# Transformer layer with relative-position attention, cross-attention and routed expert feed-forward

A Trainium2 kernel in raw Bass, and a series of changes to it. Each change is traced through the code, then its result is given.

The kernel runs in stages, each with its own buffers, semaphores and one instruction stream per engine. In `stage_attention` the tensor engine fills two PSUM tensors `mx` with 64 score units per head, the vector engine reduces each unit to partial row maxima in `pieces`, and `mx_done` and `mx_taken` pass each bank back and forth. `stage_rows` works through 8 turns of 4 slots: the sync engine loads `cin` and `xin`, the vector engine splits `cin` into `ch` and `cl`, and the tensor engine multiplies both by the output weights. Residual sums, normalisation and cross-attention over 77 context rows follow in the same turn. Within a stage the engines hand over through counting semaphores, several of which start at a nonzero value so that the first turn finds its buffers free.

## The inputs

The reference program's inputs, by name, type and shape:

~~~text
x: float32 [2, 2048, 512]
ctx_1024: float32 [2, 77, 512]
L0_attn_Wq: float32 [512, 512]
L0_attn_bq: float32 [512]
L0_attn_Wk: float32 [512, 512]
L0_attn_bk: float32 [512]
L0_attn_Wv: float32 [512, 512]
L0_attn_bv: float32 [512]
L0_attn_Wo: float32 [512, 512]
L0_attn_bo: float32 [512]
L0_attn_et_gate: float32 [1, 1, 1]
L0_attn_is_gate: float32 [1, 1, 1]
L0_attn_time_bias: float32 [1, 1, 250]
L0_xattn_Wq: float32 [512, 512]
L0_xattn_bq: float32 [512]
L0_xattn_Wk: float32 [512, 512]
L0_xattn_bk: float32 [512]
L0_xattn_Wv: float32 [512, 512]
L0_xattn_bv: float32 [512]
L0_ffn_scores: float32 [2048, 8]
L0_ffn_expert_weights: float32 [2048, 2]
L0_ffn_expert_indices: int32 [2048, 2]
L0_ffn_w1: float32 [8, 512, 2048]
L0_ffn_w2: float32 [8, 2048, 512]
L0_ffn_bias: float32 [512]
~~~

## The kernel

This version passes the check below. Parts that the changes do not touch are left out, as marked.

~~~python
from contextlib import ExitStack
import concourse.bass as bass
from concourse import mybir
F32 = mybir.dt.float32
F32R = mybir.dt.float32r
I32 = mybir.dt.int32
ALU = mybir.AluOpType
ACT = mybir.ActivationFunctionType
AX = mybir.AxisListType
P = 128
B, T, D = 2, 2048, 512
H = 16
HD = D // H
NROW = B * T
KD = D // P
NB = T // P
NH = B * H
TB_LEN = 250
TB_MID = TB_LEN // 2
EPS = 1e-5
QSCALE = 1.0 / float(HD) ** 0.5
XSCALE = 1.0 / float(D) ** 0.5
LC = 77
NE, FF = 8, 2048
FC = FF // P
NTOK = 2048
TOPK = 2
NCOL = NTOK // P * TOPK
NTILE = (NTOK * TOPK) // P + NE - 1
NSTEP = NB - 2
ROW_STEP = 3 * HD
ROW_SHIFT = ROW_STEP + 2 * NSTEP
ROWS = ROW_SHIFT + 2
BAND = 3 * P
G = 4
GT = G * P
NG = NROW // GT
# ... lines 38 to 41 left out
def stage_setup(nc, d, m):
    with ExitStack() as c:
        def sb(name, shape, dt=F32):
            return c.enter_context(nc.sbuf_tensor(name, shape, dt))
        def sem(name):
            return c.enter_context(nc.semaphore(name))
# ... lines 48 to 93 left out
        pt = [c.enter_context(nc.psum_tensor(f"pt{i}", [P, 512], F32)) for i in range(4)]
        pr = c.enter_context(nc.psum_tensor("pr", [P, 512], F32))
        pq = c.enter_context(nc.psum_tensor("pq", [P, 512], F32))
# ... lines 97 to 115 left out
        V_EXT, V_OH, V_POS = 9, 15, 33
# ... lines 117 to 154 left out
        def _(pool):
# ... lines 156 to 174 left out
            for col in range(NCOL):
                pool.indirect_dma_start(m.perm_d, bass.IndirectOffsetOnAxis(m.pos[:, col:col + 1], 0),
                                        toki[:, col:col + 1], None).then_inc(perm_out, 16)
        @block.scalar
        def _(act):
# ... lines 180 to 205 left out
        def _(dve):
# ... lines 207 to 210 left out
            dve.wait_ge(eneg_done, 1)
            dve.tensor_scalar(epl[:], eneg[:], 1.0, None, ALU.add).then_inc(v, 1)
            dve.wait_ge(v, 4)
            dve.reciprocal(sig[:], epl[:]).then_inc(v, 1)
# ... lines 215 to 220 left out
            dve.tensor_scalar(ext[:, first + TB_LEN:512], ext[:, first + TB_LEN:512],
                              trow[:, TB_LEN - 1:TB_LEN], None, ALU.add).then_inc(v, 2)
            dve.tensor_tensor(dstep[:], tbl[:], tb0[:], ALU.subtract).then_inc(v, 1)
            dve.tensor_scalar(m.c0[:], tb0[:], sig[:, 0:1], gates[:, 1:2], ALU.mult, ALU.add)
# ... lines 225 to 232 left out
            for e in range(NE):
                ins = dve.tensor_scalar(oh[:, e, :], ef[:], float(e), None, ALU.is_equal)
            ins.then_inc(v, 1)
            n = 0
# ... lines 237 to 246 left out
            for i in range(5):
# ... lines 248 to 251 left out
                src, step = sc[i], 2 * step
            dve.tensor_scalar(cntf[:], src[:, :, NCOL - 1], float(P - 1), None, ALU.add).then_inc(v, 1)
            dve.wait_ge(v, 22)
            dve.tensor_copy(cnti[:], cntf[:]).then_inc(v, 1)
            dve.wait_ge(v, 23)
            dve.tensor_scalar(cntj[:], cnti[:], 7, 7, ALU.arith_shift_right, ALU.arith_shift_left).then_inc(v, 1)
            dve.wait_ge(v, 24)
            dve.tensor_scalar(pad[:], cntj[:], float(P), None, ALU.max).then_inc(v, 1)
            dve.wait_ge(v, 25)
            src, step = pad, 1
# ... lines 262 to 284 left out
            dve.tensor_copy(m.texp[:], tacc[1][:])
            dve.tensor_scalar(m.efirst[:], base[0:1, :], 1.0 / P, None, ALU.mult).then_inc(v, 1)
            dve.wait_ge(v, 34)
            dve.tensor_scalar(m.tslot[:], m.texp[:], 1, None, ALU.bitwise_and).then_inc(v, 1)
            for b in range(B):
                dve.wait_ge(xt, 7 + b + 1)
                dve.tensor_tensor(m.vx[:, b, :], pt[2 + b][0:LC, :], xbv[0:LC, :], ALU.add).then_inc(v, 1)
            dve.tensor_copy(m.ident_r[:], m.ident[:])
            dve.tensor_scalar(m.bqs[:], m.bq[:], QSCALE, None, ALU.mult)
            dve.wait_ge(tab_turned, 1)
            dve.tensor_copy(m.t1[:], pq[:, 0:BAND]).then_inc(v, 1)
# ... lines 296 to 357 left out
def stage_project(nc, d, m):
    xr = d["x"].rearrange("b (n t p) c -> (b n) p t c", t=G, p=P)
    with ExitStack() as c:
        def sb(name, shape, dt=F32):
            return c.enter_context(nc.sbuf_tensor(name, shape, dt))
        def sem(name):
            return c.enter_context(nc.semaphore(name))
# ... lines 365 to 370 left out
        pt = [c.enter_context(nc.psum_tensor(f"ptp{i}", [P, GT], F32)) for i in range(KD)]
        pm = [c.enter_context(nc.psum_tensor(f"pmp{i}", [P, GT], F32)) for i in range(4)]
# ... lines 373 to 384 left out
        NQK = 2 * KD
        NMM = NQK + G
        LAST = NG - 2
        @block.sync
        def _(sp):
            for j in range(2):
                sp.sem_inc(part_out[j], 32)
                sp.dma_start(xg[j][:], xr[j]).then_inc(x_in[j], 16)
            def group(n, par, more):
                if more:
                    sp.wait_ge(x_turned, KD * (n + 1))
                    sp.dma_start(xg[par][:], xr[n + 2]).then_inc(x_in[par], 16)
                for j in range(NQK):
                    sp.wait_ge(ql_done, NQK * n + j + 1 + 2)
                    dst = (m.q_d, m.k_d)[j // KD]
                    rows = slice((j % KD) * P, (j % KD + 1) * P)
                    sp.dma_start(dst[0, n, rows, :], qh[j % 2][:].bitcast(F32)).then_inc(part_out[j % 2], 16)
                    sp.dma_start(dst[1, n, rows, :], ql[j % 2][:].bitcast(F32)).then_inc(part_out[j % 2], 16)
            with sp.Fori(0, LAST // 2) as i:
                for par in range(2):
                    group(2 * i + par, par, True)
            for n in range(LAST, NG):
                group(n, n % 2, False)
            for j in range(2):
                sp.wait_ge(part_out[j], 32 * (NQK // 2 * NG + 1))
        @block.scalar
        def _(act):
            def turn(n, par):
                act.wait_ge(x_read, n + 1)
                for k in range(KD):
                    act.wait_ge(x_turned, KD * n + k + 1)
                    act.copy(xh[par][:, k, :], pt[k][:]).then_inc(xh_done, 1)
            def scale(n):
                for j in range(NQK):
                    act.wait_ge(mm_done, (NMM - 1) * n + j + 1)
                    act.wait_ge(ql_done, NQK * n + j + 1)
                    bias = (m.bqs if j < KD else m.bk)[:, j % KD:j % KD + 1]
                    act.activation(qf[j % 2][:], pm[j % 4][:], ACT.Identity, bias=bias,
                                   scale=QSCALE if j < KD else 1.0).then_inc(qf_done, 1)
            turn(0, 0)
            with act.Fori(0, LAST // 2) as i:
                for par in range(2):
                    turn(2 * i + par + 1, 1 - par)
                    scale(2 * i + par)
            turn(NG - 1, 1)
            scale(NG - 2)
            scale(NG - 1)
        @block.vector
        def _(dve):
            dve.sem_inc(ql_done, 2)
            dve.sem_inc(v_done, G)
            def turn(n, par):
                for k in range(KD):
# ... lines 438 to 463 left out
        def _(pe):
            pe.sem_inc(x_read, 2)
            def turn(n, par, uses):
                pe.wait_ge(x_in[par], 16 * uses)
                for k in range(KD):
                    if not isinstance(n, int) or n > 0:
                        pe.wait_ge(xl_done, KD * (n - 1) + k + 1)
                    for t in range(G):
# ... lines 472 to 499 left out
def band_cols(blk, lo, hi):
    a, b = max(lo, P * (blk - 1)), min(hi, P * (blk + 2))
    return (a, b, a - P * (blk - 1)) if a < b else None
def max_pieces(qb, kc):
    lo, hi = 512 * kc, 512 * (kc + 1)
    band = band_cols(qb, lo, hi)
    if band is None:
        return [(0, 512, None)]
    a, b, f = band
    out = [(0, a - lo, None)] if a > lo else []
    out.append((a - lo, b - lo, f))
    return out + ([(b - lo, 512, None)] if b < hi else [])
NPIECE = 8
MAX_UNITS = NB * 4
PER_STEP = 5
def stage_stack_rows(nc, d, m):
    with ExitStack() as c:
        def sb(name, shape, dt=F32):
            return c.enter_context(nc.sbuf_tensor(name, shape, dt))
# ... lines 519 to 523 left out
        shaped = c.enter_context(nc.semaphore("shaped"))
        rows_made = c.enter_context(nc.semaphore("rows_made"))
        rows_in = c.enter_context(nc.semaphore("rows_in"))
        block = c.enter_context(nc.Block())
        @block.gpsimd
        def _(pool):
            pool.memset(hot[:], 1.0).then_inc(shaped, 1)
            pool.memset(far[:], 1.0).then_inc(shaped, 1)
            pool.wait_ge(shaped, 2)
            pool.affine_select(out=hot[:], in_=hot[:], compare_op=ALU.is_ge, fill=0.0, base=0,
                               pattern=[[1, T]], channel_multiplier=-P).then_inc(shaped, 1)
            pool.affine_select(out=far[:], in_=far[:], compare_op=ALU.is_ge, fill=0.0, base=-2 * P,
                               pattern=[[1, T]], channel_multiplier=-P).then_inc(shaped, 1)
            pool.wait_ge(shaped, 4)
            pool.affine_select(out=hot[:], in_=hot[:], compare_op=ALU.is_gt, fill=0.0, base=P,
                               pattern=[[-1, T]], channel_multiplier=P).then_inc(shaped, 1)
        @block.vector
        def _(dve):
            dve.memset(one[:].bitcast(F32), 1.0)
            dve.wait_ge(shaped, 5)
            dve.tensor_copy(hot_r[:], hot[:])
            dve.tensor_scalar(far_r[0][:], far[:], m.dhi[0:NSTEP, :].bitcast(F32), None, ALU.mult)
            dve.tensor_scalar(far_r[1][:], far[:], m.dlo[0:NSTEP, :], None, ALU.mult).then_inc(rows_made, 1)
        @block.sync
        def _(sp):
            sp.wait_ge(rows_made, 1)
            for u in range(4):
                for i in range(2):
                    lo = ROW_STEP + i * NSTEP
                    sp.dma_start(m.qst[u][lo:lo + NSTEP, :].bitcast(F32), hot_r[:].bitcast(F32)).then_inc(rows_in, 16)
                    sp.dma_start(m.kst[u][lo:lo + NSTEP, :].bitcast(F32), far_r[i][:].bitcast(F32)).then_inc(rows_in, 16)
                for n in range(T // 512):
                    sp.dma_start(m.kst[u][ROW_SHIFT:ROWS, n * 512:(n + 1) * 512].bitcast(F32),
                                 one[:].bitcast(F32)).then_inc(rows_in, 16)
            sp.wait_ge(rows_in, 16 * 32)
def stage_attention(nc, d, m):
    with ExitStack() as c:
        def sb(name, shape, dt=F32):
            return c.enter_context(nc.sbuf_tensor(name, shape, dt))
        def sem(name):
            return c.enter_context(nc.semaphore(name))
# ... lines 565 to 580 left out
        st = [c.enter_context(nc.psum_tensor(f"st{i}", [P, 1024], F32)) for i in range(2)]
        mx = [c.enter_context(nc.psum_tensor(f"mx{i}", [P, 512], F32)) for i in range(2)]
        acc = c.enter_context(nc.psum_tensor("acc", [P, 512], F32))
        den = c.enter_context(nc.psum_tensor("den", [P, 512], F32))
# ... lines 585 to 589 left out
        pv_done = sem("pv_done")
        acc_taken = sem("acc_taken")
        mx_done = [sem(f"mx_done{i}") for i in range(2)]
        mx_taken = [sem(f"mx_taken{i}") for i in range(2)]
        m_chain = sem("m_chain")
        shift_done = sem("shift_done")
# ... lines 596 to 601 left out
        CTX_INC = 16 * 16
        LOOPS = NH // 4 - 1
        USES = (MAX_UNITS // 2 + 1, MAX_UNITS // 2)
# ... lines 605 to 611 left out
        def _(sp):
# ... lines 613 to 620 left out
            for i in range(2):
                sp.sem_inc(ctx_out[i], 16)
            sp.wait_ge(mx_taken[0], USES[0] + 1)
            sp.dma_start(m.qst[0][ROW_SHIFT:ROW_SHIFT + 1, :].bitcast(F32), sh_hi[:].bitcast(F32)).then_inc(shift_in, 16)
            sp.dma_start(m.qst[0][ROW_SHIFT + 1:ROWS, :].bitcast(F32), sh_lo[:].bitcast(F32)).then_inc(shift_in, 16)
            def head(hh, i, u, last):
                if not last:
                    sp.wait_ge(mx_taken[0], USES[0] * (hh + 2) + 1)
                    nxt = m.qst[(u + 1) % 4]
                    sp.dma_start(nxt[ROW_SHIFT:ROW_SHIFT + 1, :].bitcast(F32), sh_hi[:].bitcast(F32)).then_inc(shift_in, 16)
                    sp.dma_start(nxt[ROW_SHIFT + 1:ROWS, :].bitcast(F32), sh_lo[:].bitcast(F32)).then_inc(shift_in, 16)
                if not isinstance(hh, int):
                    sp.wait_ge(s_done[1], NB * (hh + 1))
                    load_stacks(i * 2 + (u // B + 2), u % B, u)
# ... lines 635 to 644 left out
        def _(pool):
            pool.sem_inc(norm_done, 1)
            def copy_v(h, batch, par):
                src = m.v[:, batch * NB:(batch + 1) * NB, :].rearrange("p b (h e) -> p b h e", e=HD)
                pool.tensor_copy(vh[par][:], src[:, :, h, :]).then_inc(v_copied, 1)
            copy_v(0, 0, 0)
            def head(hh, i, u, last):
                if not last:
                    pool.wait_ge(acc_taken, hh + 1)
                    nu = u + 1
                    copy_v(i * 2 + nu // B, nu % B, nu % 2)
                pool.wait_ge(rec_done, hh + 1)
                pool.wait_ge(ctx_out[u % 2], CTX_INC * (i * 2 + u // 2) + 16)
                out = cxo[u % 2][:].rearrange("p j i -> p i j")
                pool.tensor_tensor(out, acc_s[:].rearrange("p (i j) -> p i j", j=16),
                                   rec_s[:].rearrange("p (i j) -> p i j", j=16), ALU.mult).then_inc(norm_done, 1)
            four_heads(pool, head)
        @block.scalar
        def _(act):
            for i in range(2):
                act.sem_inc(e_done[i], 1)
            def head(hh, i, u, last):
                for kb in range(NB):
                    act.wait_ge(pv_done, NB * hh + kb + 1)
                    for half in range(2):
                        act.wait_ge(s_done[half], NB * hh + kb + 1)
                        act.activation(prob[kb % 2][:, half * 1024:(half + 1) * 1024], st[half][:],
                                       ACT.Exp).then_inc(e_done[half], 1)
            four_heads(act, head)
        @block.vector
        def _(dve):
            for i in range(2):
                dve.sem_inc(mx_taken[i], 1)
            dve.memset(pieces[:], -3.0e38).then_inc(acc_taken, 1)
            dve.wait_ge(acc_taken, 1)
            def maxima(hh):
                slot = [0] * NB
                n_band = 0
                for unit in range(MAX_UNITS):
                    qb, kc, bank = unit // 4, unit % 4, unit % 2
                    dve.wait_ge(mx_done[bank], MAX_UNITS // 2 * hh + unit // 2 + 1)
                    cuts = max_pieces(qb, kc)
                    for a, b, f in cuts:
                        out = pieces[:, qb, slot[qb]:slot[qb] + 1]
                        slot[qb] += 1
                        if f is None:
                            ins = dve.tensor_reduce(out, mx[bank][:, a:b], AX.X, ALU.max)
                        else:
                            dve.wait_ge(mx_taken[bank], USES[bank] * hh + unit // 2 + 1)
                            dve.wait_ge(acc_taken, 1)
                            ins = dve.tensor_tensor_reduce(junk[bank][:, 0:b - a], mx[bank][:, a:b],
                                                           m.t1[:, f:f + b - a], 1.0, -3.0e38, ALU.add, ALU.max, out)
                    ins.then_inc(mx_taken[bank], 1)
                assert max(slot) <= NPIECE
                for bank in range(2):
                    dve.wait_ge(mx_taken[bank], USES[bank] * hh + MAX_UNITS // 2 + 1)
                dve.tensor_reduce(mq[:], pieces[:], AX.X, ALU.max).then_inc(m_chain, 1)
                dve.wait_ge(m_chain, 2 * hh + 1)
                dve.tensor_scalar(mfull[:], mq[:], m.c0[:, 0:1], None, ALU.add).then_inc(m_chain, 1)
                dve.wait_ge(m_chain, 2 * hh + 2)
                dve.tensor_scalar(shift[:], mfull[:], -1.0, m.c0[:, 0:1], ALU.mult, ALU.add).then_inc(shift_done, 1)
                dve.wait_ge(turned, hh + 1)
                if not isinstance(hh, int) or hh > 0:
                    dve.wait_ge(shift_in, 32 * hh)
                dve.tensor_copy(sh_hi[:], mx[0][0:NB, 0:P]).then_inc(sh_own, 1)
                dve.wait_ge(sh_own, hh + 1)
                dve.tensor_tensor(sh_lo[:], mx[0][0:NB, 0:P], sh_hi[:].bitcast(F32), ALU.subtract).then_inc(mx_taken[0], 1)
            def take(hh):
                dve.wait_ge(pv_done, NB * (hh + 1) + 2)
                dve.wait_ge(norm_done, hh + 1)
                dve.tensor_copy(acc_s[:], acc[:])
                dve.tensor_copy(sum_s[:], den[:]).then_inc(acc_taken, 1)
                dve.wait_ge(acc_taken, hh + 2)
                dve.reciprocal(rec_s[:], sum_s[:]).then_inc(rec_done, 1)
            maxima(0)
            def head(hh, i, u, last):
                if not last:
                    maxima(hh + 1)
                take(hh)
            four_heads(dve, head)
        @block.tensor
        def _(pe):
            pe.sem_inc(pv_done, 2)
            def max_unit(hh, u, unit):
                qb, kc, bank = unit // 4, unit % 4, unit % 2
                pe.wait_ge(mx_taken[bank], USES[bank] * hh + unit // 2 + 1)
                pe.matmul(mx[bank][:], m.qst[u][0:ROW_SHIFT, qb * P:(qb + 1) * P],
                          m.kst[u][0:ROW_SHIFT, kc * 512:(kc + 1) * 512], start=True, stop=True)\
                    .then_inc(mx_done[bank], 1)
            def turn_shift(hh):
                pe.wait_ge(shift_done, hh + 1)
                pe.wait_ge(mx_taken[0], USES[0] * hh + MAX_UNITS // 2 + 1)
                pe.transpose(mx[0][0:NB, 0:P], shift[:], m.ident[:]).then_inc(turned, 1)
            def scores(hh, u, kb, half):
                pe.wait_ge(e_done[half], NB * hh + kb + 1)
                for n in range(2):
                    q0 = half * 1024 + n * 512
                    band = band_cols(kb, q0, q0 + 512)
                    ins = pe.matmul(st[half][:, n * 512:(n + 1) * 512], m.kst[u][0:ROWS, kb * P:(kb + 1) * P],
                                    m.qst[u][0:ROWS, q0:q0 + 512], start=True, stop=band is None)
                    if band:
                        a, b, f = band
                        o = a - half * 1024
                        for part in (m.t2hi, m.t2lo):
                            ins = pe.matmul(st[half][:, o:o + b - a], m.ident_r[:], part[:, f:f + b - a],
                                            start=False, stop=part is m.t2lo)
                ins.then_inc(s_done[half], 1)
            def values(hh, par, kb):
                for half in range(2):
                    pe.wait_ge(e_done[half], NB * hh + kb + 2)
                if kb == 0:
                    pe.wait_ge(acc_taken, hh + 1)
                for dst, lhs in ((acc, vh[par][:, kb, :]), (den, m.ones[:, 0:HD])):
                    for g in range(4):
# ... lines 759 to 761 left out
            pe.wait_ge(stack_in[0], 96)
            for unit in range(MAX_UNITS):
                max_unit(0, 0, unit)
            turn_shift(0)
            def head(hh, i, u, last):
                pe.wait_ge(shift_in, 32 * (hh + 1))
                nu = (u + 1) % 4
                if not last:
                    pe.wait_ge(stack_in[nu], 96 * (i + 1 + (u == 3)))
                units = list(range(MAX_UNITS)) if not last else []
                for kb in range(NB):
                    scores(hh, u, kb, 0)
# ... lines 774 to 782 left out
                    else:
                        values(hh, u % 2, kb - 1)
                    if kb == NB - 2 and not last:
                        turn_shift(hh + 1)
                values(hh, u % 2, NB - 1)
            four_heads(pe, head)
SLOTS = 4
def stage_rows(nc, d, m, out):
    with ExitStack() as c:
        def sb(name, shape, dt=F32):
            return c.enter_context(nc.sbuf_tensor(name, shape, dt))
        def sem(name):
            return c.enter_context(nc.semaphore(name))
        def slots(name, shape, dt=F32):
            return [sb(f"{name}{u}", shape, dt) for u in range(SLOTS)]
        bo, fb = sb("bo", [P, D]), sb("fb_r", [P, D])
        cin, xin = slots("cin", [P, KD, P]), slots("xin", [P, D])
        ch, cl = slots("ch", [P, KD, P], F32R), slots("cl", [P, KD, P], F32R)
        xb, res1 = slots("xb", [P, D]), slots("res1", [P, D])
        stats, mean = slots("stats", [P, 6]), slots("mean", [P, 2])
        veps, rstd = slots("veps", [P, 1]), slots("rstd", [P, 1])
        half, eps = sb("half", [P, 1]), sb("eps", [P, 1])
        x2, x2T = slots("x2", [P, D]), slots("x2T", [P, KD, P])
        nmax, esum, rsum = slots("nmax", [P, 1]), slots("esum", [P, 1]), slots("rsum", [P, 1])
        pe_, peT = slots("pex", [P, LC]), slots("pexT", [LC, P])
        res2, x3 = slots("res2", [P, D]), slots("x3", [P, D])
        res3, fin = slots("res3", [P, D]), slots("fin", [P, D])
        pa = [c.enter_context(nc.psum_tensor(f"pa{u}", [P, 512], F32)) for u in range(SLOTS)]
        pb = [c.enter_context(nc.psum_tensor(f"pb{u}", [P, 512], F32)) for u in range(SLOTS)]
        bias_in = sem("bias_in")
        tile_in = [sem(f"tile_in{u}") for u in range(SLOTS)]
        cut = sem("cut")
        xb_done = sem("xb_done")
        proj_done = sem("proj_done")
        res_done = sem("res_done")
        stats_done = sem("stats_done")
        aggr_done = sem("aggr_done")
        rsum_done = sem("rsum_done")
        mid_done = sem("mid_done")
        veps_done = sem("veps_done")
        rstd_done = sem("rstd_done")
        x2_done = sem("x2_done")
        x2_turned = sem("x2_turned")
        x2T_done = sem("x2T_done")
        cs_done = sem("cs_done")
        nmax_done = sem("nmax_done")
        ex_done = sem("ex_done")
        ex_turned = sem("ex_turned")
        exT_done = sem("exT_done")
# ... lines 832 to 835 left out
        TURNS = NB // SLOTS
        xrow = d["x"].rearrange("b (n p) c -> (b n) p c", p=P)
        x3row = m.x3_d.rearrange("(n p) c -> n p c", p=P)
        orow = out.rearrange("b (n p) c -> b n p c", p=P)
        def batches(eng, body):
            for b in range(B):
                with eng.Fori(0, TURNS) as i:
                    body(i + TURNS * b, i, b)
        def norms(t, b, k):
            done = SLOTS * (2 * t if b == 0 else 2 * TURNS + 3 * (t - TURNS))
            return done + SLOTS * k
        @block.sync
        def _(sp):
            sp.dma_start(bo[:], bcast_rows(d["L0_attn_bo"])).then_inc(bias_in, 16)
            sp.dma_start(fb[:], bcast_rows(d["L0_ffn_bias"])).then_inc(bias_in, 16)
            for u in range(SLOTS):
                sp.sem_inc(stored[u], 16)
            def load(row, t):
                for u in range(SLOTS):
                    sp.wait_ge(cut, 2 * SLOTS * t + 2 * (u + 1))
                    sp.wait_ge(xb_done, SLOTS * t + u + 1)
                    sp.dma_start(cin[u][:].rearrange("p k r -> p (k r)"), m.ctx_d[row + u]).then_inc(tile_in[u], 16)
                    sp.dma_start(xin[u][:], xrow[row + u]).then_inc(tile_in[u], 16)
            def body(t, i, b):
                load(SLOTS * t, t)
                for u in range(SLOTS):
                    sp.wait_ge(x3_done, SLOTS * t + u + 1 + SLOTS)
                    if b == 0:
                        sp.dma_start(x3row[SLOTS * i + u], x3[u][:]).then_inc(stored[u], 16)
                    else:
                        sp.dma_start(orow[1, SLOTS * i + u], fin[u][:]).then_inc(stored[u], 16)
            batches(sp, body)
            for u in range(SLOTS):
                sp.wait_ge(stored[u], 16 * (B * TURNS + 1))
        @block.gpsimd
        def _(pool):
            pool.memset(eps[:], EPS)
            pool.memset(half[:], -0.5).then_inc(xb_done, SLOTS)
            pool.wait_ge(xb_done, SLOTS)
            pool.wait_ge(bias_in, 32)
            def body(t, i, b):
                for u in range(SLOTS):
                    pool.wait_ge(tile_in[u], 32 * (t + 1))
                    pool.wait_ge(x3_done, SLOTS * t + u + 1)
                    pool.tensor_tensor(xb[u][:], xin[u][:], bo[:], ALU.add).then_inc(xb_done, 1)
                for k in range(2 + b):
                    for u in range(SLOTS):
                        pool.wait_ge(aggr_done, norms(t, b, k) + u + 1)
                        pool.tensor_tensor(veps[u][:], mean[u][:, 1:2], eps[:], ALU.add).then_inc(veps_done, 1)
                    for u in range(SLOTS):
                        pool.wait_ge(veps_done, norms(t, b, k) + u + 1)
                        pool.tensor_tensor(rstd[u][:], veps[u][:], half[:], ALU.pow).then_inc(rstd_done, 1)
            batches(pool, body)
        @block.scalar
        def _(act):
            def body(t, i, b):
                for u in range(SLOTS):
                    act.wait_ge(x2_turned, SLOTS * t + u + 1)
                    act.copy(x2T[u][:], pb[u][:].rearrange("p (k r) -> p k r", k=KD)).then_inc(x2T_done, 1)
                for u in range(SLOTS):
                    act.wait_ge(nmax_done, SLOTS * t + u + 1)
                    act.activation(pe_[u][:], pa[u][:, 0:LC], ACT.Exp, bias=nmax[u][:, 0:1],
                                   accum_out=esum[u][:]).then_inc(ex_done, 1)
                for u in range(SLOTS):
                    act.wait_ge(ex_turned, SLOTS * t + u + 1)
                    act.copy(peT[u][:], pb[u][0:LC, 0:P]).then_inc(exT_done, 1)
            batches(act, body)
        @block.vector
        def _(dve):
            dve.sem_inc(cut, 2 * SLOTS)
            dve.sem_inc(x3_done, SLOTS)
            def normalise(t, b, k, src, dst, dst_done):
                n = norms(t, b, k)
                for u in range(SLOTS):
                    dve.wait_ge(res_done, n + u + 1)
                    dve.bn_stats(stats[u][:], src[u][:]).then_inc(stats_done, 1)
                for u in range(SLOTS):
                    dve.wait_ge(stats_done, n + u + 1)
                    dve.wait_ge(bias_in, 32)
                    dve.bn_aggr(mean[u][:], stats[u][:]).then_inc(aggr_done, 1)
                for u in range(SLOTS):
                    dve.wait_ge(rstd_done, n + u + 1)
                    dve.tensor_scalar(dst[u][:], src[u][:], mean[u][:, 0:1], rstd[u][:, 0:1],
                                      ALU.subtract, ALU.mult).then_inc(dst_done, 1)
            def body(t, i, b):
                for u in range(SLOTS):
                    dve.wait_ge(tile_in[u], 32 * (t + 1))
                    dve.tensor_copy(ch[u][:], cin[u][:]).then_inc(cut, 1)
                    dve.wait_ge(cut, 2 * SLOTS * (t + 1) + 2 * u + 1)
                    dve.tensor_tensor(cl[u][:], cin[u][:], ch[u][:].bitcast(F32), ALU.subtract).then_inc(cut, 1)
                for u in range(SLOTS):
                    dve.wait_ge(proj_done, SLOTS * t + u + 1)
                    dve.wait_ge(xb_done, SLOTS * (t + 1) + u + 1)
                    dve.tensor_tensor(res1[u][:], pa[u][:], xb[u][:], ALU.add).then_inc(res_done, 1)
                normalise(t, b, 0, res1, x2, x2_done)
                for u in range(SLOTS):
                    dve.wait_ge(cs_done, SLOTS * t + u + 1)
                    dve.tensor_reduce(nmax[u][:], pa[u][:, 0:LC], AX.X, ALU.max, negate=True).then_inc(nmax_done, 1)
                for u in range(SLOTS):
                    dve.wait_ge(ex_done, SLOTS * t + u + 1)
                    dve.reciprocal(rsum[u][:], esum[u][:]).then_inc(rsum_done, 1)
                for u in range(SLOTS):
                    dve.wait_ge(cv_done, SLOTS * t + u + 1)
                    dve.wait_ge(rsum_done, SLOTS * t + u + 1)
                    dve.scalar_tensor_tensor(out=res2[u][:], in0=pa[u][:], scalar=rsum[u][:, 0:1], in1=x2[u][:],
                                             op0=ALU.mult, op1=ALU.add).then_inc(res_done, 1)
                for u in range(SLOTS):
                    dve.wait_ge(stored[u], 16 * (t + 1))
                if b == 0:
                    normalise(t, b, 1, res2, x3, x3_done)
                else:
                    normalise(t, b, 1, res2, x3, mid_done)
                    for u in range(SLOTS):
                        dve.wait_ge(mid_done, SLOTS * i + u + 1)
                        dve.tensor_tensor(res3[u][:], x3[u][:], fb[:], ALU.add).then_inc(res_done, 1)
                    normalise(t, b, 2, res3, fin, x3_done)
            dve.wait_ge(bias_in, 32)
            batches(dve, body)
        @block.tensor
        def _(pe):
            def body(t, i, b):
                for u in range(SLOTS):
                    pe.wait_ge(cut, 2 * SLOTS * (t + 1) + 2 * (u + 1))
                    pe.wait_ge(x3_done, SLOTS * t + u + 1)
                    terms = [((ch, cl)[x][u][:, k, :], m.woT[w][:, k, :])
                             for x, w in ((0, 0), (1, 0), (0, 1)) for k in range(KD)]
                    for n, (lhs, rhs) in enumerate(terms):
                        ins = pe.matmul(pa[u][:], lhs, rhs, start=(n == 0), stop=(n == len(terms) - 1))
                    ins.then_inc(proj_done, 1)
                for u in range(SLOTS):
                    pe.wait_ge(x2_done, SLOTS * t + u + 1)
                    for k in range(KD):
                        ins = pe.transpose(pb[u][:, k * P:(k + 1) * P], x2[u][:, k * P:(k + 1) * P], m.ident[:])
                    ins.then_inc(x2_turned, 1)
                for u in range(SLOTS):
                    pe.wait_ge(x2T_done, SLOTS * t + u + 1)
                    pe.matmul(pa[u][:, 0:LC], m.ones[0:1, :], m.g0[:, b, :], start=True, stop=False)
                    for k in range(KD):
                        ins = pe.matmul(pa[u][:, 0:LC], x2T[u][:, k, :], m.g[:, b, k, :], start=False,
                                        stop=(k == KD - 1))
# ... lines 976 to 983 left out
def stage_experts(nc, d, m, out):
    with ExitStack() as c:
        def sb(name, shape, dt=F32):
            return c.enter_context(nc.sbuf_tensor(name, shape, dt))
        def sem(name):
            return c.enter_context(nc.semaphore(name))
# ... lines 990 to 997 left out
        ph = c.enter_context(nc.psum_tensor("ph", [P, FF], F32))
        pt = [c.enter_context(nc.psum_tensor(f"pte{i}", [P, 512], F32)) for i in range(2)]
        py = c.enter_context(nc.psum_tensor("py", [P, 512], F32))
        px = c.enter_context(nc.psum_tensor("px", [P, 512], F32))
        w_in = sem("w_in")
        picked = sem("picked")
        rows_in = [sem(f"rows_in{i}") for i in range(2)]
        x_turned = sem("ex_turned_x")
# ... lines 1006 to 1014 left out
        PAIRS = NTILE // 2
# ... lines 1016 to 1018 left out
        def tiles(eng, body):
            with eng.Fori(0, PAIRS) as i:
                for par in range(2):
                    body(2 * i + par, i, par)
            body(NTILE - 1, PAIRS, 0)
        @block.sync
        def _(sp):
            for e in range(NE):
                if e >= 2:
                    first = sp.value_load(m.efirst[0:1, e - 1:e], min_val=1, max_val=NTILE)
                    sp.wait_ge(y_done, first + 1)
                if e >= 1:
                    sp.wait_ge(w_in, 32 * e)
                sp.dma_start(w1[:, e % 2], w1v[e]).then_inc(w_in, 16)
                sp.dma_start(w2[:, e % 2], w2v[e]).then_inc(w_in, 16)
        @block.gpsimd
        def _(pool):
            def body(t, i, par):
                pool.wait_ge(x_turned, t + 1)
                pool.tensor_copy(pick[par][:], m.perm[:, bass.ds(t, 1)]).then_inc(picked, 1)
                pool.wait_ge(picked, t + 1)
                pool.wait_ge(picked, 1)
                pool.indirect_dma_start(xg[par][:], None, m.x3_d, bass.IndirectOffsetOnAxis(pick[par][:], 0))\
                    .then_inc(rows_in[par], 16)
            tiles(pool, body)
        @block.scalar
        def _(act):
            for j in range(4):
                act.sem_inc(g_done[j], 1)
            act.sem_inc(y_copied, 1)
            for i in range(2):
                act.sem_inc(y_out[i], 16)
            def copy_y(t, i, par):
                act.wait_ge(y_done, t + 2)
                act.wait_ge(y_out[par], 16 * (i + 1))
                act.copy(yt[par][:], py[:]).then_inc(y_copied, 1)
                act.wait_ge(y_copied, t + 2)
                act.dma_start(yrow[t], yt[par][:]).then_inc(y_out[par], 16)
            def body(t, i, par):
                for j in range(4):
                    act.wait_ge(h_done[j], t + 1)
                    act.wait_ge(ht_done, 4 * t + j + 1)
                    act.activation(hid[:, j * 512:(j + 1) * 512], ph[:, j * 512:(j + 1) * 512], ACT.Gelu)\
                        .then_inc(g_done[j], 1)
                copy_y(t, i, par)
            tiles(act, body)
            act.wait_ge(y_out[0], 16 * (PAIRS + 2))
            act.wait_ge(y_out[1], 16 * (PAIRS + 1))
        @block.vector
        def _(dve):
            dve.sem_inc(ht_copied, 2)
            def copy_x(t, par):
                dve.wait_ge(x_turned, t + 1 + 2)
                dve.tensor_copy(xgT[par][:], px[:].rearrange("p (k r) -> p k r", k=KD)).then_inc(xT_done, 1)
            copy_x(0, 0)
            def body(t, i, par):
                if not isinstance(t, int):
                    copy_x(t + 1, 1 - par)
                for j in range(4):
                    dve.wait_ge(ht_done, 4 * t + j + 1 + 4)
                    if j == 0:
                        dve.wait_ge(y_done, t + 1)
                    dve.tensor_copy(hidT[:, 4 * j:4 * j + 4, :], pt[j % 2][:].rearrange("p (k r) -> p k r", k=4))\
                        .then_inc(ht_copied, 1)
            tiles(dve, body)
        @block.tensor
        def _(pe):
            pe.sem_inc(x_turned, 2)
            pe.sem_inc(ht_done, 4)
            pe.sem_inc(y_done, 1)
            def turn_x(t, i, par):
                pe.wait_ge(rows_in[par], 16 * (i + 1))
                if not isinstance(t, int) or t > 0:
                    pe.wait_ge(xT_done, t)
                for k in range(KD):
# ... lines 1094 to 1126 left out
            def body(t, i, par):
                slot = up(t, par)
                if not isinstance(t, int):
                    turn_x(t + 1, i + par, 1 - par)
                down(t, slot)
            tiles(pe, body)
    stage_combine(nc, d, m, out)
def stage_combine(nc, d, m, out):
    with ExitStack() as c:
        def sb(name, shape, dt=F32):
            return c.enter_context(nc.sbuf_tensor(name, shape, dt))
        def sem(name):
            return c.enter_context(nc.semaphore(name))
        N = NTOK // P
# ... lines 1141 to 1164 left out
        def _(sp):
            sp.dma_start(fb[:], bcast_rows(d["L0_ffn_bias"])).then_inc(own_in, 16)
            sp.dma_start(x3[:], m.x3_d.rearrange("(n p) c -> p n c", p=P)).then_inc(own_in, 16)
            for n in range(N):
                sp.wait_ge(fin_done, n + 1)
                sp.dma_start(orow[0, n], fin[n % 2][:]).then_inc(fin_out[n % 2], 16)
            for i in range(2):
                sp.wait_ge(fin_out[i], 16 * (N // 2))
        @block.gpsimd
        def _(pool):
            def gather(n):
                for j in range(TOPK):
                    pool.indirect_dma_start(yg[n % 4][j][:], None, m.y_d,
                                            bass.IndirectOffsetOnAxis(m.pos[:, TOPK * n + j:TOPK * n + j + 1], 0))\
                        .then_inc(y_in[n % 4], 16)
            pool.memset(half[:], -0.5).then_inc(c_veps, 1)
            for n in range(4):
                gather(n)
            for n in range(N):
                pool.wait_ge(c_aggr, n + 1)
                pool.tensor_scalar(veps[n % 2][:], mean[n % 2][:, 1:2], EPS, None, ALU.add).then_inc(c_veps, 1)
                pool.wait_ge(c_veps, n + 2)
                pool.tensor_tensor(rstd[n % 2][:], veps[n % 2][:], half[:], ALU.pow).then_inc(c_rstd, 1)
                if n + 4 < N:
                    gather(n + 4)
        @block.vector
        def _(dve):
            dve.wait_ge(own_in, 32)
            for n in range(N):
                i = n % 2
                dve.tensor_tensor(xs[i][:], x3[:, n, :], fb[:], ALU.add).then_inc(xs_done, 1)
                dve.wait_ge(y_in[n % 4], 32 * (n // 4 + 1))
                dve.wait_ge(xs_done, n + 1)
                dve.scalar_tensor_tensor(out=s1[i][:], in0=yg[n % 4][0][:], scalar=m.tokw[:, TOPK * n:TOPK * n + 1],
                                         in1=xs[i][:], op0=ALU.mult, op1=ALU.add).then_inc(sum_chain, 1)
                dve.wait_ge(sum_chain, 3 * n + 1)
                dve.scalar_tensor_tensor(out=s2[i][:], in0=yg[n % 4][1][:],
                                         scalar=m.tokw[:, TOPK * n + 1:TOPK * n + 2],
                                         in1=s1[i][:], op0=ALU.mult, op1=ALU.add).then_inc(sum_chain, 1)
                dve.wait_ge(sum_chain, 3 * n + 2)
                dve.bn_stats(stats[i][:], s2[i][:]).then_inc(sum_chain, 1)
                dve.wait_ge(sum_chain, 3 * n + 3)
                dve.bn_aggr(mean[i][:], stats[i][:]).then_inc(c_aggr, 1)
                dve.wait_ge(c_rstd, n + 1)
                if n >= 2:
                    dve.wait_ge(fin_out[i], 16 * (n // 2))
                dve.tensor_scalar(fin[i][:], s2[i][:], mean[i][:, 0:1], rstd[i][:, 0:1],
                                  ALU.subtract, ALU.mult).then_inc(fin_done, 1)
def build(nc, d, out):
    m = Mem()
    m.ext_t = nc.dram_tensor("ext_scr", [1, 512], F32)
    m.ext_d = m.ext_t.ap()
    m.perm_d = nc.dram_tensor("perm_scr", [NTILE * P, 1], I32).ap()
    m.q_d = nc.dram_tensor("q_scr", [2, NG, D, GT], F32).ap()
    m.k_d = nc.dram_tensor("k_scr", [2, NG, D, GT], F32).ap()
    m.ctx_d = nc.dram_tensor("ctx_scr", [NH, P, KD * P], F32).ap()
    m.x3_d = nc.dram_tensor("x3_scr", [NTOK, D], F32).ap()
    m.y_d = nc.dram_tensor("y_scr", [NTILE * P, D], F32).ap()
    with ExitStack() as c:
        def sb(name, shape, dt=F32):
            return c.enter_context(nc.sbuf_tensor(name, shape, dt))
# ... lines 1226 to 1239 left out
        with nc.sbuf_tensor("v", [P, NROW // P, D], F32) as m.v:
            with ExitStack() as cw:
                for n in ("wqT", "wkT", "wvT"):
                    m.__dict__[n] = [cw.enter_context(nc.sbuf_tensor(f"{n}{i}", [P, KD, D], F32R)) for i in range(2)]
# ... lines 1244 to 1248 left out
INPUTS = ["x", "ctx_1024", "L0_attn_Wq", "L0_attn_bq", "L0_attn_Wk", "L0_attn_bk", "L0_attn_Wv", "L0_attn_bv",
# ... lines 1250 to 1252 left out
def kernel(**inputs):
# ... lines 1254 to 1259 left out
    for name in INPUTS:
        a = _np.ascontiguousarray(inputs[name])
        arrays[f"in_{name}"] = a
        d[name] = nc.dram_tensor(f"in_{name}", a.shape, _mybir.dt.from_np(a.dtype), kind="ExternalInput").ap()
    out = nc.dram_tensor("out_rows", (B, T, D), F32, kind="ExternalOutput").ap()
# ... lines 1265 to 1268 left out
~~~

## The check

Each version is built for the chip and then run in the instruction-level simulator with its race detector on. The run must end, and the outputs must be finite and agree with the reference within bounds. A version can fail by a data race (a PSUM bank conflict among them), a semaphore race, a deadlock, NaN or inf, wrong values, a read of memory that it has not written, or a refusal by the build. The simulator fills memory that was never written with NaN and refuses most reads of bytes that still belong to an earlier tile.

## Change 1, to the kernel above

~~~diff
--- before.py
+++ after.py
@@ -690,8 +690,6 @@
                         if f is None:
                             ins = dve.tensor_reduce(out, mx[bank][:, a:b], AX.X, ALU.max)
                         else:
-                            dve.wait_ge(mx_taken[bank], USES[bank] * hh + unit // 2 + 1)
-                            dve.wait_ge(acc_taken, 1)
                             ins = dve.tensor_tensor_reduce(junk[bank][:, 0:b - a], mx[bank][:, a:b],
                                                            m.t1[:, f:f + b - a], 1.0, -3.0e38, ALU.add, ALU.max, out)
                     ins.then_inc(mx_taken[bank], 1)
@@ -811,6 +809,7 @@
         pb = [c.enter_context(nc.psum_tensor(f"pb{u}", [P, 512], F32)) for u in range(SLOTS)]
         bias_in = sem("bias_in")
         tile_in = [sem(f"tile_in{u}") for u in range(SLOTS)]
+        cut_hi = sem("cut_hi")
         cut = sem("cut")
         xb_done = sem("xb_done")
         proj_done = sem("proj_done")
@@ -852,7 +851,7 @@
                 sp.sem_inc(stored[u], 16)
             def load(row, t):
                 for u in range(SLOTS):
-                    sp.wait_ge(cut, 2 * SLOTS * t + 2 * (u + 1))
+                    sp.wait_ge(cut, SLOTS * t + u + 1)
                     sp.wait_ge(xb_done, SLOTS * t + u + 1)
                     sp.dma_start(cin[u][:].rearrange("p k r -> p (k r)"), m.ctx_d[row + u]).then_inc(tile_in[u], 16)
                     sp.dma_start(xin[u][:], xrow[row + u]).then_inc(tile_in[u], 16)
@@ -902,7 +901,7 @@
             batches(act, body)
         @block.vector
         def _(dve):
-            dve.sem_inc(cut, 2 * SLOTS)
+            dve.sem_inc(cut, SLOTS)
             dve.sem_inc(x3_done, SLOTS)
             def normalise(t, b, k, src, dst, dst_done):
                 n = norms(t, b, k)
@@ -910,8 +909,8 @@
                     dve.wait_ge(res_done, n + u + 1)
                     dve.bn_stats(stats[u][:], src[u][:]).then_inc(stats_done, 1)
                 for u in range(SLOTS):
+                    dve.wait_ge(bias_in, 32)
                     dve.wait_ge(stats_done, n + u + 1)
-                    dve.wait_ge(bias_in, 32)
                     dve.bn_aggr(mean[u][:], stats[u][:]).then_inc(aggr_done, 1)
                 for u in range(SLOTS):
                     dve.wait_ge(rstd_done, n + u + 1)
@@ -920,8 +919,8 @@
             def body(t, i, b):
                 for u in range(SLOTS):
                     dve.wait_ge(tile_in[u], 32 * (t + 1))
-                    dve.tensor_copy(ch[u][:], cin[u][:]).then_inc(cut, 1)
-                    dve.wait_ge(cut, 2 * SLOTS * (t + 1) + 2 * u + 1)
+                    dve.tensor_copy(ch[u][:], cin[u][:]).then_inc(cut_hi, 1)
+                    dve.wait_ge(cut_hi, SLOTS * t + u + 1)
                     dve.tensor_tensor(cl[u][:], cin[u][:], ch[u][:].bitcast(F32), ALU.subtract).then_inc(cut, 1)
                 for u in range(SLOTS):
                     dve.wait_ge(proj_done, SLOTS * t + u + 1)
@@ -955,7 +954,7 @@
         def _(pe):
             def body(t, i, b):
                 for u in range(SLOTS):
-                    pe.wait_ge(cut, 2 * SLOTS * (t + 1) + 2 * (u + 1))
+                    pe.wait_ge(cut, SLOTS * (t + 1) + u + 1)
                     pe.wait_ge(x3_done, SLOTS * t + u + 1)
                     terms = [((ch, cl)[x][u][:, k, :], m.woT[w][:, k, :])
                              for x, w in ((0, 0), (1, 0), (0, 1)) for k in range(KD)]
@@ -1036,8 +1035,8 @@
             def body(t, i, par):
                 pool.wait_ge(x_turned, t + 1)
                 pool.tensor_copy(pick[par][:], m.perm[:, bass.ds(t, 1)]).then_inc(picked, 1)
+                pool.wait_ge(picked, 1)
                 pool.wait_ge(picked, t + 1)
-                pool.wait_ge(picked, 1)
                 pool.indirect_dma_start(xg[par][:], None, m.x3_d, bass.IndirectOffsetOnAxis(pick[par][:], 0))\
                     .then_inc(rows_in[par], 16)
             tiles(pool, body)
~~~

The change removes two waits before `tensor_tensor_reduce` in `maxima`, counts the `ch` copies on a new `cut_hi` while `cut` counts only the `cl` subtractions, and swaps two pairs of adjacent waits. Two things are to be checked: whether the remaining wait on `mx_done[bank]` orders successive writes of `junk[bank]`, and whether every `cut` and `cut_hi` threshold matches its new count.

`junk[bank]` is written only by `tensor_tensor_reduce`, and `max_pieces` gives a unit at most one banded piece, so the next write comes in a later unit of that bank. In `max_unit` the matmul waits for `mx_taken[bank]` at `USES[bank] * hh + unit // 2 + 1`, the very threshold of the deleted wait, before it raises `mx_done[bank]`. The increment sits on a unit's last piece, and VectorE's queue is strict FIFO (the Trainium skill, PSUM page), so it follows the unit's `junk` write. `mx_done[bank]` therefore carries the order. `acc_taken` is awaited at 1 ahead of `maxima(0)` and never falls.

`cut` starts at 4 and gains one per `cl`, so it stands at 4(t+1)+u+1 after slot `u` of turn `t`: the tensor engine's threshold. The sync engine's 4t+u+1 is the `cl` of turn t-1. `cut_hi` starts at 0 and reaches 4t+u+1 with the `ch` copy. `cl` issues behind that wait, so `cut` vouches for both buffers. Each swapped pair still gates the same instruction with both conditions.

Verdict: it passes the check.

Result: the version passed the check.

## Change 2, on top of change 1

~~~diff
--- before.py
+++ after.py
@@ -682,8 +682,9 @@
                 n_band = 0
                 for unit in range(MAX_UNITS):
                     qb, kc, bank = unit // 4, unit % 4, unit % 2
-                    dve.wait_ge(mx_done[bank], MAX_UNITS // 2 * hh + unit // 2 + 1)
-                    cuts = max_pieces(qb, kc)
+                    scored = MAX_UNITS // 2 * hh + unit // 2 + 1
+                    dve.wait_ge(mx_done[bank], scored)
+                    cuts = sorted(max_pieces(qb, kc), key=lambda piece: piece[2] is not None)
                     for a, b, f in cuts:
                         out = pieces[:, qb, slot[qb]:slot[qb] + 1]
                         slot[qb] += 1
~~~

The change names the `mx_done` threshold `scored` and sorts each unit's `cuts` so that the piece with a band offset is processed last. Two things are to be checked: whether the increment of `mx_taken[bank]` on the reordered last piece still covers every read of `mx[bank]`, and whether the final maximum over `pieces` is independent of which slot each piece fills.

Each unit is cut into at most two pieces, and at most one has a band offset. For `qb` = 0, `kc` = 0 the list is (0, 256, 128), (256, 512, None); the sort puts the plain piece first. `ins` is the last instruction issued, so `mx_taken[bank]` now rises with the `tensor_tensor_reduce`. VectorE's queue is strict FIFO (the Trainium skill, TensorE page), so the plain `tensor_reduce` ahead of it has read its columns by then. Each unit still gives one increment, and the matmul that refills `mx[bank]` waits for it. The same increment covers the `junk[bank]` write that a later unit repeats. `scored` is the old expression.

A piece carries its own `a`, `b` and `f` through the sort, so its columns and its `m.t1` slice stay matched. `slot[qb]` advances once per piece: `qb` = 0 still fills five of the eight slots, with slots 0 and 1 exchanged, and the other three keep -3.0e38 from the memset. `dve.tensor_reduce(mq[:], pieces[:], AX.X, ALU.max)` takes an exact maximum over all eight, which no permutation changes.

Verdict: it passes the check.

Result: the version passed the check.

## Change 3, on top of change 2

~~~diff
--- before.py
+++ after.py
@@ -955,7 +955,7 @@
         def _(pe):
             def body(t, i, b):
                 for u in range(SLOTS):
-                    pe.wait_ge(cut, SLOTS * (t + 1) + u + 1)
+                    pe.wait_ge(cut, 2 * SLOTS * (t + 1) + 2 * (u + 1))
                     pe.wait_ge(x3_done, SLOTS * t + u + 1)
                     terms = [((ch, cl)[x][u][:, k, :], m.woT[w][:, k, :])
                              for x, w in ((0, 0), (1, 0), (0, 1)) for k in range(KD)]
~~~

The change raises the `cut` threshold that the tensor engine awaits in `stage_rows` to a formula with two counts per slot. Two things are to be checked: whether the increments of `cut` by the vector engine can reach that threshold in every turn `t`, and whether the work that produces those increments can proceed without the `proj_done` that follows this wait.

In the version it starts from, `dve.sem_inc(cut, SLOTS)` sets `cut` to 4, the `ch` copies count on `cut_hi`, and only the `cl` subtraction adds to `cut`, once per slot. Turn 0 therefore brings `cut` to 4+4 = 8, and turn `t` ends at 4(t+1)+4. The tensor engine's new threshold for `t` = 0, `u` = 0 is 8+2 = 10, two more than turn 0 can give.

The counts 9 and 10 come from slots 0 and 1 of turn 1. Between them and the end of turn 0's first loop, the vector engine meets `dve.wait_ge(proj_done, SLOTS * t + u + 1)`, which asks for 1. `proj_done` rises only on the last projection matmul of a slot, and that matmul stands behind the tensor engine's wait for 10.

The circle closes: the tensor engine holds at `cut` = 8 and needs turn 1's subtractions; the vector engine holds at `proj_done` = 0 and needs turn 0's matmul. The sync engine cannot help, since it waits for an `x3_done` that the vector engine raises later in turn 0. Nothing moves again.

Verdict: it deadlocks.

Result: the version deadlocked.

~~~text
DeadlockException: Deadlock detected!
simulate(): machine quiescent with 7 timeline(s) still parked — deadlock:
  Core 0: DVE waits for PE, PE waits for DVE.
  The program has branches, so an instruction said to be still to come may never run.
  Core 0: DVE is stuck at I-12593 (FusedRegOps, just before kernel.py:929): proj_done (Sem167) is 0 and must be >= 1. PE I-10624 (Matmult, kernel.py:963) would add 1, but comes 12 instructions after I-12601, where PE is stuck; 7 more instructions would add to it.
  Core 0: PE is stuck at I-12601 (FusedRegOps, just before kernel.py:963): cut (Sem165) is 8 and must be >= 10. DVE I-10214 (TensorTensor, kernel.py:925) adds 1 on each pass of its loop, and DVE is stuck in that loop at I-12593; 7 more instructions would add to it.
[cut]
~~~

## Change 4, to the kernel above

~~~diff
--- before.py
+++ after.py
@@ -682,8 +682,9 @@
                 n_band = 0
                 for unit in range(MAX_UNITS):
                     qb, kc, bank = unit // 4, unit % 4, unit % 2
-                    dve.wait_ge(mx_done[bank], MAX_UNITS // 2 * hh + unit // 2 + 1)
-                    cuts = max_pieces(qb, kc)
+                    scored = MAX_UNITS // 2 * hh + unit // 2 + 1
+                    dve.wait_ge(mx_done[bank], scored)
+                    cuts = sorted(max_pieces(qb, kc), key=lambda piece: piece[2] is not None)
                     for a, b, f in cuts:
                         out = pieces[:, qb, slot[qb]:slot[qb] + 1]
                         slot[qb] += 1
~~~

The change stores the `mx_done` threshold in `scored` and reorders `cuts` in `maxima` so that unbanded pieces come before the banded one. Two things are to be checked: whether `mx_taken[bank]`, incremented by the last instruction of the new order, releases `mx[bank]` only after all its reads, and whether each piece keeps its own columns and its own slot in `pieces`.

The reads of `mx[bank]` in one unit are its pieces, at most two, issued one after the other on the vector engine. For `qb` = 3, `kc` = 1 they are (0, 128, 256) and (128, 512, None); the sort issues the plain one first. `ins.then_inc(mx_taken[bank], 1)` lands on the banded one. VectorE's queue is strict FIFO (the Trainium skill, PSUM page), so both reads are over when it fires. The wait ahead of the banded piece asks for `USES[bank] * hh + unit // 2 + 1`, which is the initial 1 plus the counts of all earlier work on that bank. It needs nothing from the unit in hand, so placing the plain piece before it blocks nothing.

Each tuple moves whole: columns 0:128 still meet `m.t1[:, 256:384]`, and columns 128:512 still go through `tensor_reduce`. `out` is taken from `slot[qb]` as each piece is issued, so every piece has a slot of its own. `qb` = 3 uses six of `NPIECE` = 8, and the maximum over the row ignores which of the six holds which value.

Verdict: it passes the check.

Result: the version passed the check.

## Change 5, to the kernel above

~~~diff
--- before.py
+++ after.py
@@ -852,7 +852,7 @@
                 sp.sem_inc(stored[u], 16)
             def load(row, t):
                 for u in range(SLOTS):
-                    sp.wait_ge(cut, 2 * SLOTS * t + 2 * (u + 1))
+                    sp.wait_ge(cut, SLOTS * t + u + 1)
                     sp.wait_ge(xb_done, SLOTS * t + u + 1)
                     sp.dma_start(cin[u][:].rearrange("p k r -> p (k r)"), m.ctx_d[row + u]).then_inc(tile_in[u], 16)
                     sp.dma_start(xin[u][:], xrow[row + u]).then_inc(tile_in[u], 16)
~~~

The change lowers the `cut` threshold that the sync engine awaits in `load` before refilling `cin[u]` and `xin[u]`, leaving the increments unchanged. Two things are to be checked: whether the new threshold implies that both vector reads of `cin[u]` from the previous turn have finished before the DMA overwrites it, and whether the `xb_done` wait by itself protects `xin[u]`.

`cut` starts at 8 and gains two per slot, so both reads of `cin[u]` in turn t-1 are over when it stands at 8t+2(u+1). The new threshold is 4t+u+1: for `t` = 1 it asks for 5 to 8, which the initial 8 already meets. This wait no longer protects `cin[u]`. `xb_done` starts at 4 from the `half` memset, and 4t+u+1 is reached by the addition that reads `xin[u]` in turn t-1. That protects `xin[u]` but says nothing of `cin[u]`.

The order for `cin[u]` comes from the body of the sync engine. `load` for turn `t` is called after turn t-1's store loop, which waits for `x3_done` at 4(t-1)+u+1+4 for all four slots. With 4 initial counts, that is the final normalisation of every slot of turn t-1. The vector engine reaches it only after passing that turn's `proj_done` waits, and each projection matmul waits for `cut` at 8t+2(u+1). Both reads of `cin[u]` have thus completed before the DMA is issued.

Verdict: it passes the check.

Result: the version passed the check.

## Change 6, on top of change 2

~~~diff
--- before.py
+++ after.py
@@ -691,6 +691,8 @@
                         if f is None:
                             ins = dve.tensor_reduce(out, mx[bank][:, a:b], AX.X, ALU.max)
                         else:
+                            dve.wait_ge(mx_taken[bank], USES[bank] * hh + unit // 2 + 1)
+                            dve.wait_ge(acc_taken, 1)
                             ins = dve.tensor_tensor_reduce(junk[bank][:, 0:b - a], mx[bank][:, a:b],
                                                            m.t1[:, f:f + b - a], 1.0, -3.0e38, ALU.add, ALU.max, out)
                     ins.then_inc(mx_taken[bank], 1)
~~~

The change adds waits on `mx_taken[bank]` and `acc_taken` before each `tensor_tensor_reduce` in `maxima`. Two things are to be checked: whether the `mx_taken[bank]` threshold is reached without the increment of the unit now being processed, for every `hh` and both entries of `USES`, and whether `acc_taken` has reached 1 independently of any instruction behind this wait.

`mx_taken[bank]` starts at 1, gains one at the last piece of each unit, and for bank 0 one more per head from the `sh_lo` subtraction. A head thus adds 33 to bank 0 and 32 to bank 1, the two entries of `USES`. Before unit 8 of head 2, bank 0 holds 1+66+4 = 71, and the wait asks for 66+4+1 = 71. Before unit 13, bank 1 holds 1+64+6 = 71 against 64+6+1. The plain piece, sorted first, carries no increment, and none of its own is needed. The matmul in `max_unit` passed this same threshold before raising `mx_done[bank]`, which the vector engine has already awaited as `scored`, so the wait holds on arrival.

`acc_taken` gets its first count from `dve.memset(pieces[:], -3.0e38).then_inc(acc_taken, 1)`, which precedes every call of `maxima`. The vector engine waits for that 1 once before `maxima(0)`, and later counts from `take` only raise it. The second wait therefore never depends on work behind it, and both pass without changing what is computed.

Verdict: it passes the check.

Result: the version passed the check.
